# A change to a kernel

A Trainium2 kernel in raw Bass. Each change is traced through the code before it is run; then its result is given, and at the end why.

## The inputs

The reference program's inputs, by name, type and shape:

~~~text
x: float32 [4, 512, 512]
ctx_1024: float32 [4, 512, 256]
L0_attn_Wq: float32 [512, 512]
L0_attn_Wk: float32 [512, 512]
L0_attn_Wv: float32 [512, 512]
L0_attn_Wo: float32 [512, 512]
L0_attn_splat_positions: float32 [16, 8, 32]
L0_attn_splat_directions: float32 [16, 8, 32]
L0_attn_splat_log_scales: float32 [16, 8]
L0_attn_splat_log_amplitudes: float32 [16, 8]
L0_attn_directional_strength: float32 []
L0_attn_gsa_strength: float32 []
L0_xattn_in_proj_w: float32 [512, 256]
L0_xattn_conv_w: float32 [512, 4]
L0_xattn_conv_b: float32 [512]
L0_xattn_x_proj_w: float32 [48, 512]
L0_xattn_dt_proj_w: float32 [512, 16]
L0_xattn_dt_proj_b: float32 [512]
L0_xattn_A_log: float32 [512, 16]
L0_xattn_D: float32 [512]
L0_ffn_w_gate_up: float32 [4096, 512]
L0_ffn_w_proj: float32 [512, 2048]
~~~

## The kernel

This version passes the check below. Parts that the changes do not touch are left out, as marked.

~~~python
from contextlib import ExitStack
import concourse.bass as bass
from concourse import mybir
F32 = mybir.dt.float32
F32R = mybir.dt.float32r
BF16 = mybir.dt.bfloat16
F16 = mybir.dt.float16
ALU = mybir.AluOpType
ACT = mybir.ActivationFunctionType
AX_X = mybir.AxisListType.X
P = 128
B, S, H = 4, 512, 512
NH, D, NS = 16, 32, 8
DM, DI, DS, DR, DC = 256, 512, 16, 16, 4
HID = 4 * H
GS = 64
KT = H // P
KC = DM // P
NG = NH * D // P
HG = P // D
NT = HID // P
NQ = 3 * KT * P // GS
HALVES_EARLY = 9
SCALE = float(D) ** -0.5
LN_EPS = 1e-5
RMS_EPS = 2.0 ** -23
EXP_LN_SET = 6
F_RING = 3
def decoder_layer(nc, x, ctx_in, Wq, Wk, Wv, Wo, pos, dirs, log_scales, log_amps, dir_strength,
                  gsa_strength, in_proj, conv_w, conv_b, x_proj, dt_proj, dt_bias, A_log, D_skip,
                  w_gu, w_proj, out):
    with ExitStack() as stack:
        def sb(name, shape, dt=F32):
            return stack.enter_context(nc.sbuf_tensor(name, shape, dt))
        def sem(name):
            return stack.enter_context(nc.semaphore(name))
        def dram(name, shape, dt=F32):
            return nc.dram_tensor(name, shape, dt, kind="Internal").ap()
# ... lines 39 to 43 left out
        ps = stack.enter_context(nc.psum_tensor("ps", [P, 8, 512], F32))
        W = sb("W", [P, 4, KT, H])
# ... lines 46 to 60 left out
        POSSQ, NPD, NINV, AMP, DIRS, ONEMD, BL, ONEMB = range(8)
        NONEMB, NBL, EPS = 11, 12, 13
        DL = sb("DL", [P, KT, S])
        DU = sb("DU", [P, KT, S])
        YA = sb("YA", [P, KT, S])
        dA = sb("dA", [P, 2, 2, S])
        ST = sb("ST", [P, 2, 2, S])
        BC = sb("BC", [P, 2, 2, S])
        CN = sb("CN", [P, KT, DM])
        XIN = sb("XIN", [P, KT, H])
        X1 = sb("X1", [P, KT, H])
        XA = sb("XA", [P, KT, S])
        V = sb("V", [P, KT, H])
        XHL = V[:, :, :].bitcast(F16).rearrange("p k (z s) -> p z k s", z=2)
        QS = [sb(f"QS{i}", [P, HG, S], F32R) for i in range(2)]
        KS = [sb(f"KS{i}", [P, HG, S], F32R) for i in range(2)]
        HL = QS[1]
        PT = sb("PT", [P, 2, HG, S])
        QKP = PT[:, 1, :, :].bitcast(F32R)
        U = PT[:, 0, :, :]
        XP = PT[:, 1, :, :]
        QAK = sb("QAK", [P, 5, S])
        SG = QAK[:, 0:2, :]
        HT = QAK[:, 2:4, :]
        SQ = QAK[:, 4, :]
        CT = QAK[:, 3:5, :]
        MX = sb("MX", [P, 2, KT, HG])
        BR = sb("BR", [HG, S], F32R)
        RD = sb("RD", [P, S])
        XD = sb("XD", [P, S])
        GU = sb("GU", [P, 2, KT, 2 * P], BF16)
        WP = sb("WP", [P, 2, H], F32R)
        BST = sb("BST", [P, KT, 6])
        MV = sb("MV", [P, KT, 2])
        VE = sb("VE", [P, KT])
        RS = sb("RS", [P, KT])
        KSUM = sb("KSUM", [P, 2])
# ... lines 98 to 105 left out
        s_x, s_fill, s_ev, s_q32, s_hi, s_lo = (sem(n) for n in ("s_x", "s_fill", "s_ev", "s_q32", "s_hi", "s_lo"))
        s_part = [sem(f"s_part{i}") for i in range(2)]
# ... lines 108 to 140 left out
        QW = NQ * GS
# ... lines 142 to 153 left out
        def groups(ap):
            return ap.rearrange("p (g s) -> p g s", s=GS)
        def wide(ap):
            return ap.unsqueeze(2).broadcast_to((P, NQ, GS))
        def since(engine, semaphore, count):
            if type(count) is not int or count > 0:
                engine.wait_ge(semaphore, count)
        block = stack.enter_context(nc.Block())
        def dt_bank(bb, e):
            return ps[:, 4 + e if type(bb) is int and bb == 0 else F_RING, :]
        def half(bb, n, a):
            return 2 * DS * bb + 2 * n + a
        all_halves = [(n, a) for n in range(DS) for a in range(2)]
        early, late = all_halves[:HALVES_EARLY], all_halves[HALVES_EARLY:]
        EARLY_FROM = NT + 1 - HALVES_EARLY
        PROJ_PLACES = (*range(4, 11), 12, 14)
        def tile_halves(t):
            return early[t - EARLY_FROM:t - EARLY_FROM + 1] if t >= EARLY_FROM else []
        def places(first):
            return range(4 * KT) if first else PROJ_PLACES
        def todo(first):
            return early + late if first else late
        def vector_adds(i, first):
            return i < (3 * KT if first else 6)
        def fill_halves(r, first):
            return [todo(first)[places(first).index(r)]] if r in places(first) else []
        def slot_halves(j, first):
            rest = todo(first)[len(places(first)):]
            upto = [len(rest) * share // 14 for share in (0, 3, 6, 9, 12, 14)]
            mine = rest[upto[j]:upto[j + 1]]
            if j == NG:
                return [mine]
            if j < NG - 1:
                third = len(mine) // 3
                return [[], mine[:third], [], mine[third:]]
            return [mine[len(mine) * c // KT:len(mine) * (c + 1) // KT] for c in range(KT)]
        X_CHUNK = [[4, 8, 12, 16, 16]] + [[0, 4, 10, 16, 16]] * (NG - 2)
        X_AHEAD = X_CHUNK[0][0]
        ROWS1 = (2, 3, 0, 1)
        UNITS = ((0, 0), (1, 0), (0, 1), (1, 1), (2, 0), (3, 0), (2, 1), (3, 1))
        FILL_BANKS = (0, 2, 1, 0, 2, 1, 0, 1, 6, 7, 0, 1, 6, 7, 6, 7)
        GU_USES = NT // 2
        @block.sync
        def _(sp):
            def load_small():
                n = 0
                for dst, src in (
                    (in_nat, in_proj.rearrange("(e p) d -> p e d", p=P)),
# ... lines 202 to 218 left out
            def load_x(b):
                since(sp, s_r1, KT * b)
                sp.dma_start(XIN[:, :, :], x[b].rearrange("(r p) c -> p r c", p=P)).then_inc(s_x, 16)
            def load_ctx(bb):
                since(sp, s_ct, KC * bb)
                sp.dma_start(CN[:, :, :], ctx_in[bb].rearrange("(r p) c -> p r c", p=P)).then_inc(s_cn, 16)
            def load_bc(bb, n):
                if type(bb) is not int or bb > 0 or n >= 2:
                    sp.wait_ge(s_prod, half(bb, n - 2, 1) + 1)
                sp.wait_ge(s_bcw, 16 * bb + 16)
                rows = bc_rows[bb].rearrange("(z n) s -> z n s", z=2)[:, n, :]
                sp.dma_start(BC[:, n % 2, :, :], rows.partition_broadcast(P)).then_inc(s_bc[n % 2], 16)
            def store_bc(bb):
                sp.wait_ge(s_xdc, bb + 1)
                sp.dma_start(bc_rows[bb], XD[DR:DR + 2 * DS, :]).then_inc(s_bcw, 16)
            def load_stack(b, j):
                i = j % 2
                if j >= 2:
                    sp.wait_ge(s_s, 2 * KT * NG * b + 2 * KT * (j - 1))
                else:
                    sp.wait_ge(s_part[j], 32 * KT * b + 64)
                for r, (zq, zk) in enumerate(((0, 0), (0, 1), (1, 0))):
                    for z, dst, part in ((0, QS[i], zq), (1, KS[i], zk)):
                        src = qk_parts[b, z, part, P * j:P * j + P, :].rearrange("(h p) s -> p h s", p=D)
                        sp.dma_start(dst[D * r:D * r + D, :, :].bitcast(F32), src).then_inc(s_stack[i], 16)
            def load_next_bc(b, halves):
                for n, a in halves:
                    if a == 0 and n + 1 < DS:
                        load_bc(b, n + 1)
            def attention_phase(b, last=False):
# ... lines 249 to 253 left out
                for u, (j, z) in enumerate(UNITS):
                    sp.wait_ge(s_hi, 2 * NG * b + u + 1)
                    sp.dma_start(qk_parts[b, z, 0, P * j:P * j + P, :], QKP[:, u % 2, :].bitcast(F32)).then_inc(s_part[u % 2], 16)
                    sp.wait_ge(s_lo, 2 * NG * b + u + 1)
                    sp.dma_start(qk_parts[b, z, 1, P * j:P * j + P, :], QKP[:, 2 + u % 2, :].bitcast(F32)).then_inc(s_part[u % 2], 16)
                    if u in (2, 3):
                        load_stack(b, j)
# ... lines 261 to 286 left out
            def load_weights(t, a):
                since(sp, s_wb, t - 1)
                w = wt[a].rearrange("p (m k c) -> p m k c", m=3, k=KT)
                for m in range(2):
                    sp.dma_start(wt[a][:, m * H:(m + 1) * H], w_gu[bass.ds(t * P + m * HID, P), :]).then_inc(s_wt[a], 16)
                sp.dma_start(w[:, 2, :, :], w_proj.rearrange("(k p) c -> p k c", p=P)[:, :, bass.ds(t * P, P)]).then_inc(s_wt[a], 16)
            def store_weights(t):
                sp.wait_ge(s_wev, 2 * t + 1)
                sp.dma_start(gu_tiles[t], GUo[:, :]).then_inc(s_wst[0], 16)
                sp.wait_ge(s_wev, 2 * t + 2)
                sp.dma_start(proj_tiles[t], WPo.bitcast(F32)).then_inc(s_wst[1], 16)
# ... lines 298 to 307 left out
            def weight_pair(i, last):
                for a in range(2):
                    t = 2 * i + a
                    if not last:
                        load_weights(t + 2, a)
                    if type(t) is not int or t > 0:
                        store_weights(t - 1)
# ... lines 315 to 334 left out
            sp.wait_ge(s_out, 16 * KT * B)
        @block.gpsimd
        def _(pool):
            def dBu(bb, n, a):
                g = half(bb, n, a)
                pool.wait_ge(s_du, bb + 1)
                pool.wait_ge(s_bc[n % 2], 16 * (DS // 2) * bb + 16 * (n // 2 + 1))
                if type(bb) is not int or bb > 0 or n > 0:
                    pool.wait_ge(s_yacc, g - 1)
                nc.gpsimd.tensor_tensor(ST[:, a, :, :], DU[:, 2 * a:2 * a + 2, :],
                                        BC[:, n % 2, 0:1, :].broadcast_to((P, 2, S)), ALU.mult).then_inc(s_dBu, 1)
            def rstd(b, k):
                for i, r in enumerate(ROWS1 if k == 0 else range(KT)):
                    pool.wait_ge(s_ve, 3 * KT * b + KT * k + i + 1)
                    nc.gpsimd.tensor_tensor(RS[:, r:r + 1], VE[:, r:r + 1], mhalf[:, r:r + 1], ALU.pow).then_inc(s_rs, 1)
            def add_y(bb, n, a):
                g = half(bb, n, a)
                pool.wait_ge(s_prod, g + 1)
                if type(bb) is not int or g > 0:
                    pool.wait_ge(s_yacc, g)
                if n == 0 and a == 0:
                    pool.wait_ge(s_ya, KT * (bb + 1))
                ya = YA[:, 2 * a:2 * a + 2, :]
                nc.gpsimd.tensor_tensor(ya, ya, ST[:, a, :, :], ALU.add).then_inc(s_yacc, 1)
            def attention_phase(b):
                first = type(b) is int and b == 0
                halves = todo(first)
                def half_step(n, a):
                    i = halves.index((n, a))
                    dBu(b, n, a)
                    if i > 0 and not vector_adds(i - 1, first):
                        add_y(b, *halves[i - 1])
                for r in range(4 * KT):
                    u = r - 2 * KT
                    if u >= 0:
                        pool.wait_ge(s_hi, 2 * NG * b + u + 1)
                        if u >= 2:
                            pool.wait_ge(s_part[u % 2], 32 * KT * b + 32 * (u // 2))
                        nc.gpsimd.tensor_tensor(QKP[:, 2 + u % 2, :], PT[:, 0, u % 2, :], QKP[:, u % 2, :].bitcast(F32),
                                                ALU.subtract).then_inc(s_lo, 1)
                    for n, a in fill_halves(r, first):
                        half_step(n, a)
                for z in range(2):
                    pool.wait_ge(s_dist, 2 * b + z + 1)
                    pool.wait_ge(s_pj2, 2 * b + z + 1)
                    nc.gpsimd.tensor_tensor(X1[:, 2 * z + 1, :], X1[:, 2 * z, :], X1[:, 2 * z + 1, :], ALU.subtract).then_inc(s_perp, 1)
                for j in range(NG + 1):
                    for chunk in slot_halves(j, first):
                        for n, a in chunk:
                            half_step(n, a)
                add_y(b, *halves[-1])
                rstd(b, 0)
            def ffn_phase(b, last):
                rstd(b, 1)
                for t in range(NT):
                    if not last:
                        for n, a in tile_halves(t):
                            dBu(b + 1, n, a)
                    pool.wait_ge(s_h, NT * b + t + 1)
                    if t > 0:
                        pool.wait_ge(s_acc, NT * b + t)
                    dst = RD[:, :] if t == 0 else SQ
                    nc.gpsimd.tensor_tensor(dst, HT[:, t % 2, :], HT[:, t % 2, :], ALU.mult).then_inc(s_sq, 1)
                    pool.wait_ge(s_sq, NT * b + t + 1)
                    if t == 0:
                        pool.sem_inc(s_acc, 1)
                    else:
                        nc.gpsimd.tensor_tensor(RD[:, :], RD[:, :], SQ, ALU.add).then_inc(s_acc, 1)
                if not last:
                    for n, a in tile_halves(NT):
                        dBu(b + 1, n, a)
                pool.wait_ge(s_ms, b + 1)
                nc.gpsimd.tensor_tensor(RS[:, :], VE[:, :], mhalf[:, :], ALU.pow).then_inc(s_inv, 1)
                rstd(b, 2)
            made = [0]
            def link(ins):
                made[0] += 1
                ins.then_inc(s_pool, 1)
                pool.wait_ge(s_pool, made[0])
            for buf in (xpT[:, :, :], dtT[:, :], ident[:, :], ones_bd[:, :], pos_bd[:, :, :], dir_bd[:, :, :]):
                link(nc.gpsimd.memset(buf, 0.0))
# ... lines 416 to 426 left out
            nc.gpsimd.affine_select(out=head_mask[:, :, :], in_=head_mask[:, :, :], compare_op=ALU.is_ge, fill=0.0,
                                    base=NS - 1, pattern=[[NS, NH], [0, D]], channel_multiplier=-1).then_inc(s_const, 1)
            nc.gpsimd.tensor_copy(identb[:, :], ident[:, :]).then_inc(s_const, 1)
            def weight_pair(i, last):
                for a in range(2):
                    t = 2 * i + a
                    pool.wait_ge(s_qc, 7 * t + 7)
                    nc.gpsimd.tensor_tensor(wq_[a], wb[a], wq_[a], ALU.add).then_inc(s_qr, 1)
            for i in range(3):
                weight_pair(i, False)
# ... lines 437 to 449 left out
        def _(act):
            def exp_dA(bb, n, a):
                g = half(bb, n, a)
                act.wait_ge(s_dl, bb + 1)
                if type(bb) is not int or bb > 0 or n > 0:
                    act.wait_ge(s_scan, g - 1)
                for e in range(2):
                    last = nc.scalar.activation(dA[:, a, e, 1:S], DL[:, 2 * a + e, 1:S], ACT.Exp,
                                                scale=Aneg[:, 2 * a + e, n:n + 1])
                last.then_inc(s_dA, 1)
            def prep_context(bb):
                for k in range(KC):
                    act.wait_ge(s_ct, KC * bb + k + 1)
                    nc.scalar.copy(CT[:, k, :], ps[:, 4 + k, :]).then_inc(s_ctc, 1)
            def prep_in(bb, e):
                act.wait_ge(s_ip, KT * bb + e + 1)
                bank = ps[:, 4 + (2 + e) % 4, :]
                nc.scalar.copy(XP[:, e, :], bank).then_inc(s_xp, 1)
                nc.scalar.activation(U[:, e, :], bank, ACT.Identity, bias=chan[:, 0, e:e + 1],
                                     scale=convw[:, e, DC - 1:DC]).then_inc(s_xp, 1)
            def prep_u(bb, e):
                act.wait_ge(s_cv, 3 * KT * bb + 3 * (e + 1))
                nc.scalar.activation(U[:, e, :], U[:, e, :], ACT.Silu).then_inc(s_u, 1)
            def prep_xd(bb):
                act.wait_ge(s_xd, bb + 1)
                since(act, s_bcw, 16 * bb)
                nc.scalar.copy(XD[:, :], ps[:, F_RING, :]).then_inc(s_xdc, 1)
            def prep_abs(bb, e):
                act.wait_ge(s_dt, KT * bb + e + 1)
                if e == 0 and (type(bb) is not int or bb > 0):
                    since(act, s_dA, 2 * DS * bb)
                nc.scalar.activation(DL[:, e, :], dt_bank(bb, e), ACT.Abs, bias=chan[:, 1, e:e + 1]).then_inc(s_abs, 1)
            def softplus_exp(bb):
                act.wait_ge(s_abs, KT * bb + KT)
                nc.scalar.activation(DL[:, :, :], DL[:, :, :], ACT.Exp, scale=-1.0).then_inc(s_spe, 1)
            def softplus_ln(bb):
                act.wait_ge(s_spe, bb + 1)
                nc.scalar.activation(DL[:, :, :], DL[:, :, :], ACT.Ln, bias=1.0).then_inc(s_ln, 1)
            def prep_skip(bb, e):
                act.wait_ge(s_u, KT * bb + e + 1)
                nc.scalar.activation(YA[:, e, :], U[:, e, :], ACT.Copy, scale=chan[:, 2, e:e + 1]).then_inc(s_ya, 1)
            def bias_row(b, j):
                act.wait_ge(s_tm, NG * b + j + 1)
                since(act, s_brd, 16 * NG * b + 16 * j)
                nc.scalar.mul(BR[:, :], ps[0:HG, 0, :], -1.0).then_inc(s_br, 1)
                act.wait_ge(s_br, NG * b + j + 1)
                act.dma_start(QS[j % 2][3 * D:3 * D + 1, :, :].bitcast(F32), BR[:, :].bitcast(F32)).then_inc(s_brd, 16)
            def splat_exps(b):
                for z in range(2):
                    act.wait_ge(s_perp, 2 * b + z + 1)
                    nc.scalar.activation(X1[:, 2 * z, :], X1[:, 2 * z, :], ACT.Exp, scale=par[:, NINV:NINV + 1])
                    nc.scalar.activation(X1[:, 2 * z + 1, :], X1[:, 2 * z + 1, :], ACT.Exp,
                                         scale=par[:, NINV:NINV + 1]).then_inc(s_gexp, 1)
            def load_exp_ln():
                nc.scalar.add_instruction(mybir.InstLoadActFuncSet(
                    name=nc.get_next_instruction_name(), act_func_set_id=EXP_LN_SET))
            def inverse_start(b, j):
                act.wait_ge(s_pv, KT * NG * b + KT * (j + 1))
                nc.scalar.activation(RD[:, :], ps[:, 7, :], ACT.Ln).then_inc(s_lnd, 1)
                act.wait_ge(s_lnd, NG * b + j + 1)
                nc.scalar.activation(RD[:, :], RD[:, :], ACT.Exp, scale=-1.0).then_inc(s_rd, 1)
            def x_transposed(b):
                for r in range(KT):
                    act.wait_ge(s_fill, 4 * KT * b + r + 1)
                    nc.scalar.copy(XA[:, r, :], ps[:, FILL_BANKS[r], :]).then_inc(s_ev, 1)
            def attention_phase(b):
# ... lines 516 to 523 left out
                for u in range(2 * NG):
                    bank = ps[:, FILL_BANKS[2 * KT + u], :]
                    act.wait_ge(s_fill, 4 * KT * b + 2 * KT + u + 1)
                    if u >= 2:
                        act.wait_ge(s_gsa, NG * b + u // 2)
                        act.wait_ge(s_lo, 2 * NG * b + u - 1)
                    nc.scalar.copy(PT[:, 0, u % 2, :], bank)
                    nc.scalar.square(PT[:, 0, 2 + u % 2, :], bank).then_inc(s_q32, 1)
                    if u >= 2:
                        act.wait_ge(s_part[u % 2], 32 * KT * b + 32 * (u // 2))
                    nc.scalar.copy(QKP[:, u % 2, :], bank).then_inc(s_hi, 1)
                    for n, a in fill_halves(2 * KT + u, first):
                        exp_dA(b, n, a)
                bias_row(b, 0)
                for z in range(2):
                    act.wait_ge(s_gsa, NG * (b + 1))
# ... lines 540 to 542 left out
                    nc.scalar.activation(X1[:, 2 * z + 1, :], ps[:, 3 + 2 * z, :], ACT.Square,
                                         bias=par[:, NPD:NPD + 1]).then_inc(s_pj2, 1)
                for j in range(NG):
                    halves = slot_halves(j, first)
                    if j > 0:
                        inverse_start(b, j - 1)
                    for kt in range(KT):
                        for n, a in halves[kt]:
                            exp_dA(b, n, a)
                        for p in range(2):
                            s = 2 * (KT * j + kt) + p
                            act.wait_ge(s_s, 2 * KT * NG * b + s + 1)
                            if KT * j + kt >= 2:
                                act.wait_ge(s_pv, KT * NG * b + KT * j + kt - 1)
                            elif kt == 0:
                                act.wait_ge(s_lo, 2 * NG * (b + 1))
                            else:
                                act.wait_ge(s_part[0], 32 * KT * (b + 1))
                                act.wait_ge(s_part[1], 32 * KT * (b + 1))
                            nc.scalar.activation(PT[:, kt % 2, 2 * p:2 * p + 2, :], ps[:, 2 + 2 * p:4 + 2 * p, :],
                                                 ACT.Exp, scale=SCALE).then_inc(s_exp, 1)
                        if j == 0 and kt == 0:
                            splat_exps(b)
                        if j == NG - 1 and kt == 0:
                            act.wait_ge(s_den, b + 1)
                            nc.scalar.activation(X1[:, 2, :], ps[:, 0, :], ACT.Ln, bias=par[:, EPS:EPS + 1]).then_inc(s_lnden, 1)
                            act.wait_ge(s_lnden, b + 1)
                            nc.scalar.activation(X1[:, 2, :], X1[:, 2, :], ACT.Exp, scale=-1.0).then_inc(s_rden, 1)
                            act.wait_ge(s_kat, b + 1)
                            nc.scalar.copy(QAK[:, 2, :], ps[:, 1, :]).then_inc(s_ka, 1)
                        if j + 1 < NG and kt == KT - 1:
                            bias_row(b, j + 1)
                inverse_start(b, NG - 1)
                for n, a in slot_halves(NG, first)[0]:
                    exp_dA(b, n, a)
            def ffn_phase(b, last):
                if not last:
                    prep_context(b + 1)
                for i, r in enumerate(ROWS1):
                    act.wait_ge(s_lnx, 3 * KT * b + i + 1)
                    nc.scalar.activation(V[:, r, :], X1[:, r, :], ACT.Silu).then_inc(s_z, 1)
# ... lines 584 to 640 left out
            def round_weights(t, a, pair):
                act.wait_ge(s_wt[a], 48 * pair + 48)
                since(act, s_qr, t - 1)
                nc.scalar.copy(wb[a], wt[a]).then_inc(s_wb, 1)
                act.wait_ge(s_wb, t + 1)
                nc.scalar.activation(wab[a], wb[a], ACT.Abs)
                nc.scalar.sign(wsg[a], wb[a]).then_inc(s_wabs, 1)
            def weights_out(t, a):
                act.wait_ge(s_wtr, t + 1)
                since(act, s_wst[0], 16 * t)
                src = ps[:, a, :].bitcast(BF16).rearrange("p (m k c) -> p k m c", m=2, k=KT)
                nc.scalar.copy(GUo[:, :].rearrange("p (k m c) -> p k m c", m=2, k=KT), src).then_inc(s_wev, 1)
                since(act, s_wst[1], 16 * t)
                nc.scalar.copy(WPo, ps[:, 2, :].bitcast(BF16)[:, 0:H]).then_inc(s_wev, 1)
            def weight_pair(i, last):
                for a in range(2):
                    t = 2 * i + a
                    if a == 0 or not last:
                        round_weights(t + 1, 1 - a, i + a)
                    if type(t) is not int or t > 0:
                        weights_out(t - 1, 1 - a)
# ... lines 662 to 693 left out
        def _(dve):
            def scan_half(bb, n, a):
                g = half(bb, n, a)
                st = ST[:, a, :, :]
                flat = st.rearrange("p e s -> p (e s)")
                dve.wait_ge(s_dA, g + 1)
                dve.wait_ge(s_dBu, g + 1)
                nc.vector.tensor_tensor_scan(flat, dA[:, a, :, :].rearrange("p e s -> p (e s)"), flat, 0.0,
                                             ALU.mult, ALU.add).then_inc(s_scan, 1)
                dve.wait_ge(s_scan, g + 1)
                nc.vector.tensor_tensor(st, st, BC[:, n % 2, 1:2, :].broadcast_to((P, 2, S)), ALU.mult).then_inc(s_prod, 1)
            def add_y(bb, n, a):
                g = half(bb, n, a)
                st = ST[:, a, :, :]
                dve.wait_ge(s_prod, g + 1)
                if n == 0 and a == 0:
                    dve.wait_ge(s_ya, KT * (bb + 1))
                ya = YA[:, 2 * a:2 * a + 2, :]
                nc.vector.tensor_tensor(ya, ya, st, ALU.add).then_inc(s_yacc, 1)
            def conv(bb, e):
                for k in range(DC - 2, -1, -1):
                    s = DC - 1 - k
                    n = 3 * KT * bb + 3 * e + s - 1
                    dve.wait_ge(s_xp, 2 * KT * bb + 2 * (e + 1))
                    since(dve, s_cv, n)
                    nc.vector.scalar_tensor_tensor(out=U[:, e, s:S], in0=XP[:, e, 0:S - s], scalar=convw[:, e, k:k + 1],
                                                   in1=U[:, e, s:S], op0=ALU.mult, op1=ALU.add).then_inc(s_cv, 1)
            def relu_dt(bb, e):
                dve.wait_ge(s_abs, KT * bb + e + 1)
                nc.vector.tensor_scalar(DU[:, e, :], dt_bank(bb, e), chan[:, 1, e:e + 1], 0.0, ALU.add, ALU.max).then_inc(s_rel, 1)
            def softplus_end(bb):
                dve.wait_ge(s_ln, bb + 1)
                dve.wait_ge(s_rel, KT * bb + KT)
                nc.vector.tensor_tensor(DL[:, :, :], DL[:, :, :], DU[:, :, :], ALU.add).then_inc(s_dl, 1)
                dve.wait_ge(s_dl, bb + 1)
                dve.wait_ge(s_u, KT * bb + KT)
                nc.vector.tensor_tensor(DU[:, :, :], DL[:, :, :], U, ALU.mult).then_inc(s_du, 1)
            def layernorm(b, k, add, split=None):
                base = 3 * KT * b + KT * k
                rows = ROWS1 if k == 0 else range(KT)
                for i in range(KT + 1):
# ... lines 735 to 744 left out
                    if i > 0:
                        r = rows[i - 1]
                        dve.wait_ge(s_rs, base + i)
                        nc.vector.tensor_scalar(X1[:, r, :], X1[:, r, :], MV[:, r, 0:1], RS[:, r:r + 1],
                                                ALU.subtract, ALU.mult).then_inc(s_lnx, 1)
                    if i > 1 and split:
                        split(i - 2)
            def max_tiles(b, j, lo, hi):
                for i in range(lo, hi):
                    n = 16 * j + i
                    h, qt = i // KT, i % KT
                    dve.wait_ge(s_xs, 16 * NG * b + n + 1)
                    nc.vector.tensor_reduce(MX[:, j % 2, qt, h:h + 1], ps[:, n % 2, :], AX_X, ALU.max).then_inc(s_mx, 1)
            def normalise(b, j):
                dr, vr = X1[:, 0, :], X1[:, 1, :]
                dve.wait_ge(s_rd, NG * b + j + 1)
                nc.vector.tensor_tensor(dr, ps[:, 7, :], RD[:, :], ALU.mult)
                nc.vector.scalar_tensor_tensor(out=vr, in0=ps[:, 6, :], scalar=par[:, NONEMB:NONEMB + 1],
                                               in1=RD[:, :], op0=ALU.mult, op1=ALU.mult).then_inc(s_nrm, 1)
                dve.wait_ge(s_nrm, NG * b + j + 1)
                nc.vector.scalar_tensor_tensor(out=XA[:, j, :], in0=dr, scalar=2.0, in1=vr,
                                               op0=ALU.subtract, op1=ALU.mult).then_inc(s_wrd, 1)
            def splat_affinities(b):
                for z in range(2):
                    dve.wait_ge(s_gexp, 2 * b + z + 1)
                    nc.vector.tensor_scalar(X1[:, 2 * z + 1, :], X1[:, 2 * z + 1, :], 1.0, par[:, DIRS:DIRS + 1],
                                            ALU.min, ALU.mult).then_inc(s_gdir, 1)
                for z in range(2):
                    dve.wait_ge(s_gdir, 2 * b + z + 1)
                    nc.vector.scalar_tensor_tensor(out=QAK[:, z, :], in0=X1[:, 2 * z, :], scalar=par[:, ONEMD:ONEMD + 1],
                                                   in1=X1[:, 2 * z + 1, :], op0=ALU.mult, op1=ALU.add).then_inc(s_aff, 1)
            def splat_weights(b):
                dve.wait_ge(s_aff, 2 * b + 2)
                nc.vector.reduce_sum(KSUM[:, 0:1], QAK[:, 1, :], AX_X).then_inc(s_kvm, 1)
                dve.wait_ge(s_kvm, 4 * b + 1)
                nc.vector.tensor_scalar(KSUM[:, 1:2], KSUM[:, 0:1], par[:, AMP:AMP + 1], None, ALU.mult).then_inc(s_kvm, 1)
                dve.wait_ge(s_kvm, 4 * b + 2)
                nc.vector.tensor_scalar(QAK[:, 4, 0:P].rearrange("p (h n) -> p h n", n=NS), head_mask[:, :, 0:NS],
                                        KSUM[:, 1:2], None, ALU.mult).then_inc(s_kvm, 1)
            def splat_normalise(b):
                dr = X1[:, 3, :]
                dve.wait_ge(s_rden, b + 1)
                nc.vector.scalar_tensor_tensor(out=dr, in0=ps[:, 0, :], scalar=par[:, EPS:EPS + 1], in1=X1[:, 2, :],
                                               op0=ALU.add, op1=ALU.mult)
                nc.vector.tensor_tensor(X1[:, 2, :], QAK[:, 0, :], X1[:, 2, :], ALU.mult).then_inc(s_qr0, 1)
                dve.wait_ge(s_qr0, 2 * b + 1)
                nc.vector.scalar_tensor_tensor(out=QAK[:, 0, :], in0=dr, scalar=2.0, in1=X1[:, 2, :],
                                               op0=ALU.subtract, op1=ALU.mult).then_inc(s_qr0, 1)
            def splat_kv(b):
                mask = head_mask[:, :, :].rearrange("p h d -> p (h d)")
                dve.wait_ge(s_kv, b + 1)
                nc.vector.scalar_tensor_tensor(out=QAK[:, 3, :], in0=ps[:, 1, :], scalar=par[:, AMP:AMP + 1], in1=mask,
                                               op0=ALU.mult, op1=ALU.mult).then_inc(s_kvm, 1)
            def add_splat(b, j):
                dve.wait_ge(s_wrd, NG * b + j + 1)
                dve.wait_ge(s_num, NG * b + j + 1)
                nc.vector.scalar_tensor_tensor(out=XA[:, j, :], in0=ps[:, j % 2, :], scalar=par[:, NBL:NBL + 1],
                                               in1=XA[:, j, :], op0=ALU.mult, op1=ALU.add).then_inc(s_at, 1)
            def attention_phase(b):
                first = type(b) is int and b == 0
                def fill_half(r):
                    for n, a in fill_halves(r, first):
                        scan_half(b, n, a)
                        if vector_adds(todo(first).index((n, a)), first):
                            add_y(b, n, a)
                for r in range(2 * KT):
                    fill_half(r)
                for u in range(2 * NG):
                    if u >= NG:
                        max_tiles(b, 0, 4 * (u - NG), 4 * (u - NG) + 4)
                    fill_half(2 * KT + u)
                max_tiles(b, 1, 0, X_AHEAD)
                for j in range(NG):
                    halves = slot_halves(j, first)
                    for c in range(KT):
                        if j + 1 < NG:
                            max_tiles(b, j + 1, X_CHUNK[j][c], X_CHUNK[j][c + 1])
                        if j > 0 and c == 0:
                            normalise(b, j - 1)
# ... lines 824 to 841 left out
                def add(r):
                    dve.wait_ge(s_op, KT * b + ROWS1.index(r) + 1)
                    nc.vector.tensor_tensor(X1[:, r, :], ps[:, r, :], XIN[:, r, :], ALU.add).then_inc(s_r1, 1)
                layernorm(b, 0, add)
            def ffn_phase(b, last):
# ... lines 847 to 850 left out
                def add_y_rows(r):
                    dve.wait_ge(s_yt, KT * b + r + 1)
                    nc.vector.tensor_tensor(X1[:, r, :], ps[:, r, :], X1[:, r, :], ALU.add).then_inc(s_r2, 1)
                def low_part(r):
                    rows = slice(r * P, (r + 1) * P)
                    dve.wait_ge(s_xh, KT * b + r + 1)
                    nc.vector.tensor_tensor(XHL[:, 1, :, rows], ps[:, r, :].rearrange("p (k c) -> p k c", k=KT),
                                            XHL[:, 0, :, rows], ALU.subtract).then_inc(s_xl, 1)
                layernorm(b, 1, add_y_rows, low_part)
                low_part(KT - 1)
# ... lines 861 to 863 left out
                for t in range(NT + 1):
                    if t > 0:
                        dve.wait_ge(s_hh, NT * b + t)
                        nc.vector.tensor_tensor(HL[:, 2 + (t - 1) % 2, :], HT[:, (t - 1) % 2, :],
                                                HL[:, (t - 1) % 2, :].bitcast(F32), ALU.subtract).then_inc(s_hl, 1)
                    if t < NT:
                        dve.wait_ge(s_sg, NT * b + t + 1)
# ... lines 871 to 892 left out
                def add_ffn(r):
                    nc.vector.scalar_tensor_tensor(out=X1[:, r, :], in0=ps[:, 4 + r, :], scalar=RS[:, r:r + 1],
                                                   in1=X1[:, r, :], op0=ALU.mult, op1=ALU.add).then_inc(s_r3, 1)
                layernorm(b, 2, add_ffn)
            chain = [0]
            def link(ins):
                chain[0] += 1
                ins.then_inc(s_setup, 1)
                dve.wait_ge(s_setup, chain[0])
# ... lines 902 to 948 left out
            def weight_pair(i, last):
                for a in range(2):
# ... lines 951 to 967 left out
                    dve.wait_ge(s_qc, n + 6)
                    nc.vector.tensor_tensor(wq_[a], wq_[a], wb[a], ALU.subtract).then_inc(s_qc, 1)
            weight_pair(0, False)
            for e in range(KT):
# ... lines 972 to 989 left out
        def _(pe):
            mm = nc.tensor.matmul
            def prep_context(bb):
                pe.wait_ge(s_cn, 16 * bb + 16)
                for k in range(KC):
                    for r in range(KT):
                        last = nc.tensor.transpose(ps[:, 4 + k, r * P:(r + 1) * P], CN[:, r, k * P:(k + 1) * P], ident[:, :])
                    last.then_inc(s_ct, 1)
            def prep_in(bb, e):
                if e == 0:
                    pe.wait_ge(s_ctc, KC * bb + KC)
                for k in range(KC):
                    last = mm(ps[:, 4 + (2 + e) % 4, :], inT[:, k, e * P:(e + 1) * P], CT[:, k, :],
                              start=(k == 0), stop=(k == KC - 1))
                last.then_inc(s_ip, 1)
            def prep_xd(bb):
                pe.wait_ge(s_u, KT * bb + KT)
                for e in range(KT):
                    last = mm(ps[:, F_RING, :], xpT[:, e, :], U[:, e, :], start=(e == 0), stop=(e == KT - 1))
                last.then_inc(s_xd, 1)
            def prep_dt(bb, e):
                pe.wait_ge(s_xdc, bb + 1)
                if type(bb) is not int or bb > 0:
                    pe.wait_ge(s_abs, KT * bb + e)
                    pe.wait_ge(s_rel, KT * bb + e)
                mm(dt_bank(bb, e), dtT[:, e * P:(e + 1) * P], XD[:, :], start=True, stop=True).then_inc(s_dt, 1)
            def max_scores(b, j, lo, hi):
                i = j % 2
                if lo == 0 and hi > 0:
                    pe.wait_ge(s_stack[i], 96 * (2 * b + j // 2 + 1))
                if lo == 0 and j == 0:
                    pe.wait_ge(s_hi, 2 * NG * b + 4)
                for m in range(lo, hi):
                    n = 16 * j + m
                    h, qt = m // KT, m % KT
                    if n >= 2:
                        pe.wait_ge(s_mx, 16 * NG * b + n - 1)
                    if j > 0 and m == 0:
                        since(pe, s_br, NG * b + j)
                    mm(ps[:, n % 2, :], QS[i][0:3 * D, h, qt * P:(qt + 1) * P], KS[i][0:3 * D, h, :],
                       start=True, stop=True).then_inc(s_xs, 1)
            def transpose_max(b, j):
                pe.wait_ge(s_mx, 16 * NG * b + 16 * (j + 1))
                for qt in range(KT):
                    last = nc.tensor.transpose(ps[0:HG, 0, qt * P:(qt + 1) * P], MX[:, j % 2, qt, :], ident[:, :])
                last.then_inc(s_tm, 1)
            def values(b, j, kt, bank):
                if bank == 6:
                    pe.wait_ge(s_exp, 2 * KT * NG * b + 2 * (KT * j + kt) + 2)
                    if kt == 0:
                        since(pe, s_nrm, NG * b + j)
                for h in range(HG):
                    w = V[:, kt, (HG * j + h) * D:(HG * j + h + 1) * D] if bank == 6 else ones[:, :]
                    last = mm(ps[D * h:D * h + D, bank, :], w, PT[:, kt % 2, h, :], start=(kt == 0), stop=(kt == KT - 1),
                              tile_position=(0, D * h))
                if bank == 7:
                    last.then_inc(s_pv, 1)
            def splat_products(b, pair):
                pe.wait_ge(s_q32, 2 * NG * b + 2 * pair + 2)
                for step in range(3):
                    for u in (2 * pair, 2 * pair + 1):
                        j, z = UNITS[u]
                        rows = slice(D * j, D * j + D)
                        tile = dict(tile_position=(0, D * j))
                        q32, sq = PT[:, 0, u % 2, :], PT[:, 0, 2 + u % 2, :]
                        if step == 0:
                            mm(ps[rows, 2 + 2 * z, :], ones_bd[:, :], sq, start=True, stop=False, **tile)
                        if step == 1:
                            mm(ps[rows, 2 + 2 * z, :], pos_bd[:, j, :], q32, start=False, stop=True, **tile)
                        if step == 2:
                            last = mm(ps[rows, 3 + 2 * z, :], dir_bd[:, j, :], q32, start=True, stop=True, **tile)
                last.then_inc(s_gsa, 1)
            def bank_free(b, r):
                before = [q for q in range(r) if FILL_BANKS[q] == FILL_BANKS[r]]
                if before and before[-1] < 2 * KT:
                    pe.wait_ge(s_ev, 2 * KT * b + before[-1] + 1)
                elif before:
                    pe.wait_ge(s_hi, 2 * NG * b + before[-1] - 2 * KT + 1)
            def x_transposed(b):
                pe.wait_ge(s_x, 16 * b + 16)
                for r in range(KT):
                    if r < 2:
                        since(pe, s_sg, NT * b)
                    else:
                        since(pe, s_h, NT * b)
                    bank_free(b, r)
                    for k in range(KT):
                        last = nc.tensor.transpose(ps[:, FILL_BANKS[r], k * P:(k + 1) * P],
                                                   XIN[:, k, r * P:(r + 1) * P], ident[:, :])
                    last.then_inc(s_fill, 1)
            def attention_phase(b, last_batch=False):
                for r in range(KT, 4 * KT):
                    bank = ps[:, FILL_BANKS[r], :]
                    if r == 2 * KT:
                        since(pe, s_r3, KT * b)
                    bank_free(b, r)
                    if r == KT:
                        pe.wait_ge(s_ev, 2 * KT * b + KT)
                    for k in range(KT):
                        if r < 2 * KT:
                            t = r - KT
                            last = mm(bank, XA[:, k, t * P:(t + 1) * P], W[:, 2, k, :], start=(k == 0), stop=(k == KT - 1))
                        else:
                            j, z = UNITS[r - 2 * KT]
                            last = mm(bank, W[:, z, k, j * P:(j + 1) * P], XA[:, k, :], start=(k == 0), stop=(k == KT - 1))
                    last.then_inc(s_fill, 1)
                    tile = 4 * (r - 3 * KT)
                    if r >= 3 * KT:
                        max_scores(b, 0, tile, tile + 2)
                    if r >= 2 * KT + 2 and r % 2 == 0:
                        splat_products(b, (r - 2 * KT) // 2 - 1)
                    if r >= 3 * KT:
                        max_scores(b, 0, tile + 2, tile + 4)
                transpose_max(b, 0)
                splat_products(b, NG - 1)
                max_scores(b, 1, 0, X_AHEAD)
                for j in range(NG):
                    i = j % 2
                    for kt in range(KT):
                        tiles = X_CHUNK[j][kt:kt + 2] if j + 1 < NG else (0, 0)
                        cuts = [min(tiles[0] + n, tiles[1]) for n in (0, 2, 4, 6)] + [tiles[1]]
                        for p in range(2):
                            s = 2 * (KT * j + kt) + p
                            if s < 2:
                                pe.wait_ge(s_dist, 2 * (b + 1))
                                pe.wait_ge(s_pj2, 2 * (b + 1))
                            else:
                                pe.wait_ge(s_exp, 2 * KT * NG * b + s - 1)
                            if kt == 0:
                                pe.wait_ge(s_brd, 16 * NG * b + 16 * (j + 1))
                            for h in (2 * p, 2 * p + 1):
                                last = mm(ps[:, 2 + h, :], KS[i][0:3 * D + 1, h, kt * P:(kt + 1) * P],
                                          QS[i][0:3 * D + 1, h, :], start=True, stop=True)
                            last.then_inc(s_s, 1)
                            max_scores(b, j + 1, cuts[p], cuts[p + 1])
                        if j == NG - 1 and kt == 0:
                            pe.wait_ge(s_br, NG * (b + 1))
                            pe.wait_ge(s_kvm, 4 * b + 3)
                            mm(ps[:, 0, :], QAK[:, 4, 0:P], QAK[:, 0, :], start=True, stop=True).then_inc(s_den, 1)
                            for k in range(KT):
                                last = nc.tensor.transpose(ps[:, 1, k * P:(k + 1) * P], QAK[:, 1, k * P:(k + 1) * P], ident[:, :])
                            last.then_inc(s_kat, 1)
                        if j == NG - 1 and kt == 1:
                            pe.wait_ge(s_ka, b + 1)
                            for k in range(KT):
                                last = mm(ps[:, 1, :], QAK[:, 2, k * P:(k + 1) * P], V[:, k, :], start=(k == 0), stop=(k == KT - 1))
                            last.then_inc(s_kv, 1)
                        if j + 1 < NG and kt == KT - 1:
                            transpose_max(b, j + 1)
                        for p in range(2):
                            if kt > 0:
                                values(b, j, kt - 1, 6 + p)
                            max_scores(b, j + 1, cuts[2 + p], cuts[3 + p])
                        if j == NG - 1 and kt >= 2:
                            pe.wait_ge(s_kvm, 4 * b + 4)
                            pe.wait_ge(s_qr0, 2 * b + 2)
                            for g in (2 * kt - 4, 2 * kt - 3):
                                if g >= 2:
                                    pe.wait_ge(s_at, NG * b + g - 1)
                                mm(ps[:, g % 2, :], QAK[:, 3, g * P:(g + 1) * P], QAK[:, 0, :], start=True, stop=True).then_inc(s_num, 1)
                    for bank in (6, 7):
                        values(b, j, KT - 1, bank)
                def out_products(r, groups_of_heads):
                    for j in groups_of_heads:
                        last = mm(ps[:, r, :], XA[:, j, r * P:(r + 1) * P], W[:, 3, j, :], start=(j == 0), stop=(j == NG - 1))
                    return last
# ... lines 1156 to 1161 left out
                for r in ROWS1:
                    out_products(r, (NG - 1,) if r in ROWS1[:2] else range(NG)).then_inc(s_op, 1)
            def down(b, t):
                pe.wait_ge(s_hl, NT * b + t + 1)
                pe.wait_ge(s_wp[t % 2], 16 * GU_USES * b + 16 * (t // 2 + 1))
                for r in range(KT):
                    for z in range(2):
                        last = mm(ps[:, 4 + r, :], HL[:, 2 * z + t % 2, r * P:(r + 1) * P], WP[:, t % 2, :],
                                  start=(t == 0 and z == 0), stop=(t == NT - 1 and z == 1))
                last.then_inc(s_dn, 1)
# ... lines 1172 to 1272 left out
N_PAR = 14
SETUP_MAX, SETUP_AMP, SETUP_NORM, SETUP_SPLAT = 2, 5, 9, 32
_INS = ['x', 'ctx_1024', 'L0_attn_Wq', 'L0_attn_Wk', 'L0_attn_Wv', 'L0_attn_Wo', 'L0_attn_splat_positions',
# ... lines 1276 to 1279 left out
def kernel(**inputs):
# ... lines 1281 to 1285 left out
    for name in _INS:
        a = _np.ascontiguousarray(inputs[name])
        arrays[f"in_{name}_dram"] = a
        args.append(nc.dram_tensor(f"in_{name}_dram", a.shape, mybir.dt.from_np(a.dtype), kind="ExternalInput").ap())
    args.append(nc.dram_tensor("out_0_dram", (B, S, H), F32, kind="ExternalOutput").ap())
# ... lines 1291 to 1294 left out
~~~

## The check

Each version is built for the chip and then run in the instruction-level simulator with its race detector on. The run must end, and the outputs must be finite and agree with the reference within bounds. A version can fail by a data race, a semaphore race, a deadlock, NaN or inf, wrong values, a read of memory that it has not written, or a refusal by the build. The simulator fills memory that was never written with NaN and refuses most reads of bytes that still belong to an earlier tile.

## Change 1, to the kernel above

~~~diff
--- before.py
+++ after.py
@@ -166,7 +166,7 @@
         all_halves = [(n, a) for n in range(DS) for a in range(2)]
         early, late = all_halves[:HALVES_EARLY], all_halves[HALVES_EARLY:]
         EARLY_FROM = NT + 1 - HALVES_EARLY
-        PROJ_PLACES = (*range(4, 11), 12, 14)
+        PROJ_PLACES = (*range(4, 13), 14)
         def tile_halves(t):
             return early[t - EARLY_FROM:t - EARLY_FROM + 1] if t >= EARLY_FROM else []
         def places(first):
@@ -189,6 +189,7 @@
             return [mine[len(mine) * c // KT:len(mine) * (c + 1) // KT] for c in range(KT)]
         X_CHUNK = [[4, 8, 12, 16, 16]] + [[0, 4, 10, 16, 16]] * (NG - 2)
         X_AHEAD = X_CHUNK[0][0]
+        X_FIRST = [0, 0, 5, 10, 16]
         ROWS1 = (2, 3, 0, 1)
         UNITS = ((0, 0), (1, 0), (0, 1), (1, 1), (2, 0), (3, 0), (2, 1), (3, 1))
         FILL_BANKS = (0, 2, 1, 0, 2, 1, 0, 1, 6, 7, 0, 1, 6, 7, 6, 7)
@@ -364,16 +365,19 @@
                     dBu(b, n, a)
                     if i > 0 and not vector_adds(i - 1, first):
                         add_y(b, *halves[i - 1])
+                def low_part(u):
+                    pool.wait_ge(s_hi, 2 * NG * b + u + 1)
+                    if u >= 2:
+                        pool.wait_ge(s_part[u % 2], 32 * KT * b + 32 * (u // 2))
+                    nc.gpsimd.tensor_tensor(QKP[:, 2 + u % 2, :], PT[:, 0, u % 2, :], QKP[:, u % 2, :].bitcast(F32),
+                                            ALU.subtract).then_inc(s_lo, 1)
                 for r in range(4 * KT):
-                    u = r - 2 * KT
-                    if u >= 0:
-                        pool.wait_ge(s_hi, 2 * NG * b + u + 1)
-                        if u >= 2:
-                            pool.wait_ge(s_part[u % 2], 32 * KT * b + 32 * (u // 2))
-                        nc.gpsimd.tensor_tensor(QKP[:, 2 + u % 2, :], PT[:, 0, u % 2, :], QKP[:, u % 2, :].bitcast(F32),
-                                                ALU.subtract).then_inc(s_lo, 1)
+                    if 2 * KT <= r < 3 * KT:
+                        low_part(r - 2 * KT)
                     for n, a in fill_halves(r, first):
                         half_step(n, a)
+                    if r >= 3 * KT:
+                        low_part(r - 2 * KT)
                 for z in range(2):
                     pool.wait_ge(s_dist, 2 * b + z + 1)
                     pool.wait_ge(s_pj2, 2 * b + z + 1)
@@ -549,6 +553,8 @@
                     for kt in range(KT):
                         for n, a in halves[kt]:
                             exp_dA(b, n, a)
+                        if j + 1 < NG and kt == KT - 1:
+                            bias_row(b, j + 1)
                         for p in range(2):
                             s = 2 * (KT * j + kt) + p
                             act.wait_ge(s_s, 2 * KT * NG * b + s + 1)
@@ -570,8 +576,6 @@
                             nc.scalar.activation(X1[:, 2, :], X1[:, 2, :], ACT.Exp, scale=-1.0).then_inc(s_rden, 1)
                             act.wait_ge(s_kat, b + 1)
                             nc.scalar.copy(QAK[:, 2, :], ps[:, 1, :]).then_inc(s_ka, 1)
-                        if j + 1 < NG and kt == KT - 1:
-                            bias_row(b, j + 1)
                 inverse_start(b, NG - 1)
                 for n, a in slot_halves(NG, first)[0]:
                     exp_dA(b, n, a)
@@ -811,7 +815,7 @@
                     fill_half(r)
                 for u in range(2 * NG):
                     if u >= NG:
-                        max_tiles(b, 0, 4 * (u - NG), 4 * (u - NG) + 4)
+                        max_tiles(b, 0, X_FIRST[u - NG], X_FIRST[u - NG + 1])
                     fill_half(2 * KT + u)
                 max_tiles(b, 1, 0, X_AHEAD)
                 for j in range(NG):
@@ -1085,7 +1089,11 @@
                     bank_free(b, r)
                     if r == KT:
                         pe.wait_ge(s_ev, 2 * KT * b + KT)
+                    lo, hi = X_FIRST[r - 3 * KT:r - 3 * KT + 2] if r >= 3 * KT else (0, 0)
+                    cuts = [min(lo + n, hi) for n in (0, 2, 4)] + [hi]
                     for k in range(KT):
+                        if k == KT // 2:
+                            max_scores(b, 0, cuts[0], cuts[1])
                         if r < 2 * KT:
                             t = r - KT
                             last = mm(bank, XA[:, k, t * P:(t + 1) * P], W[:, 2, k, :], start=(k == 0), stop=(k == KT - 1))
@@ -1093,13 +1101,10 @@
                             j, z = UNITS[r - 2 * KT]
                             last = mm(bank, W[:, z, k, j * P:(j + 1) * P], XA[:, k, :], start=(k == 0), stop=(k == KT - 1))
                     last.then_inc(s_fill, 1)
-                    tile = 4 * (r - 3 * KT)
-                    if r >= 3 * KT:
-                        max_scores(b, 0, tile, tile + 2)
+                    max_scores(b, 0, cuts[1], cuts[2])
                     if r >= 2 * KT + 2 and r % 2 == 0:
                         splat_products(b, (r - 2 * KT) // 2 - 1)
-                    if r >= 3 * KT:
-                        max_scores(b, 0, tile + 2, tile + 4)
+                    max_scores(b, 0, cuts[2], cuts[3])
                 transpose_max(b, 0)
                 splat_products(b, NG - 1)
                 max_scores(b, 1, 0, X_AHEAD)
@@ -1134,12 +1139,12 @@
                             for k in range(KT):
                                 last = mm(ps[:, 1, :], QAK[:, 2, k * P:(k + 1) * P], V[:, k, :], start=(k == 0), stop=(k == KT - 1))
                             last.then_inc(s_kv, 1)
-                        if j + 1 < NG and kt == KT - 1:
-                            transpose_max(b, j + 1)
                         for p in range(2):
                             if kt > 0:
                                 values(b, j, kt - 1, 6 + p)
                             max_scores(b, j + 1, cuts[2 + p], cuts[3 + p])
+                        if j + 1 < NG and kt == KT - 2:
+                            transpose_max(b, j + 1)
                         if j == NG - 1 and kt >= 2:
                             pe.wait_ge(s_kvm, 4 * b + 4)
                             pe.wait_ge(s_qr0, 2 * b + 2)
~~~

### Trace

1. Hunks in the diff's order.
 - `PROJ_PLACES` goes from 9 entries to 10: 4..12 and 14. It feeds `fill_halves` and `slot_halves` when `first` is false.
 - `X_FIRST = [0, 0, 5, 10, 16]` is new: cut points of the 16 score tiles of head group 0 over r = 12..15.
 - GpSimd: `low_part(u)` becomes a helper; for r >= 12 it follows `half_step` (QKP, s_hi, s_part, s_lo).
 - ScalarE: `bias_row(b, j + 1)` moves ahead of the exps of kt = 3 (BR, PSUM bank 0, s_tm, s_br, s_brd).
 - VectorE: `max_tiles(b, 0, ...)` uses X_FIRST (MX, banks 0 and 1, s_xs, s_mx).
 - TensorE fill loop: `lo, hi` and `cuts` per r; `max_scores` is called inside the k loop and twice after it, for every r from 4 to 15 (banks 0 and 1, s_stack, s_hi, s_mx, s_xs).
 - TensorE group loop: `transpose_max(b, j + 1)` moves from kt = 3, before the values, to kt = 2, after them (bank 0, s_tm).

2. PROJ_PLACES. For b > 0, `late` has 32 - 9 = 23 halves. Ten take places, so `rest` has 13 and `upto` = [0, 2, 5, 8, 11, 13]. Slot 0 has 2 halves, third = 0, chunks `[], [], [], two`. Slot NG gets the last 2. GpSimd, ScalarE and VectorE all use these helpers, so their half sequences stay equal; `vector_adds` still splits at 6 on both adding engines. The count comes out at 23 and every half has one place.

3. GpSimd reorder, checked for a cycle. At r = 13 with b = 0, `half_step` runs dBu(13), which needs s_yacc >= 12 (halves 0..11, added by VectorE), then `add_y` of half 12, which needs VectorE's half at r = 12. VectorE reaches that after `max_tiles(b, 0, 0, 0)`, an empty loop. ScalarE's unit 5 needs s_lo >= 8b+4, given by unit 3, which still precedes. At r = 14, `add_y` of half 13 needs VectorE to finish tiles 0..4, which TensorE issues at r = 13 once s_stack[0] is full. That load rests on units 0 and 2, whose low parts are not moved. Taken alone, this move makes no cycle.

4. X_FIRST shares. r = 12: (0, 0); r = 13: (0, 5); r = 14: (5, 10); r = 15: (10, 16). VectorE takes the same ranges at u = 4..7, so s_xs and s_mx reach 16 on both sides. Cuts at r = 13 are [0, 2, 4, 5]; at r = 15 [10, 12, 14, 16]. No tile is lost or doubled.

5. The r < 12 trips of the TensorE loop. The changed line is
 `lo, hi = X_FIRST[r - 3 * KT:r - 3 * KT + 2] if r >= 3 * KT else (0, 0)`.
 With KT = 4, the first trip is r = 4: lo = hi = 0, `cuts = [0, 0, 0, 0]`. At k == 2 the code calls `max_scores(b, 0, 0, 0)`. Does a call on an empty range emit nothing?

6. The body of `max_scores`, printed whole. `if lo == 0 and hi > 0:` is false, so the s_stack wait is skipped. The next test is
 `if lo == 0 and j == 0:` followed by `pe.wait_ge(s_hi, 2 * NG * b + 4)`.
 It has no `hi > 0`. With lo = 0 and j = 0 it is true, so TensorE emits a wait although the tile loop is empty. For b = 0 the wait is s_hi >= 4, placed in the middle of the projection of r = 4, after its k = 0 and k = 1 matmuls.

7. Who raises s_hi? The printed increment is ScalarE's `nc.scalar.copy(QKP[:, u % 2, :], bank).then_inc(s_hi, 1)`, once per u in `range(2 * NG)`, eight per batch. The consumers' counts, such as `2 * NG * b + u + 1` in `low_part` and in the SP stores, fit exactly eight per batch. ScalarE at u = 0 first waits `s_fill, 4 * KT * b + 2 * KT + u + 1` = 9 for b = 0.

8. Who raises s_fill to 9? `x_transposed` on TensorE increments it once for each r = 0..3, giving 4. The loop's `last.then_inc(s_fill, 1)` gives 5 at r = 4 and 9 at r = 8. But that increment at r = 4 hangs on the k = 3 matmul, which lies behind the s_hi wait in TensorE's own stream. s_fill therefore stays at 4. ScalarE's unit 0 waits for 9, s_hi stays at 0, and TensorE waits for 4. The cycle is TensorE -> s_hi -> ScalarE -> s_fill -> TensorE.

9. Could anything break it? Some lines of ScalarE's `attention_phase` are left out, just before the u loop. An extra s_hi increment there would let GpSimd's `low_part(0)` and the SP store of QKP run before QKP is written, against their counts, so the printed counts leave no room for it. Starting values do not help: batch b waits for 8b + 4, and batch 0 begins from 0. In the version before, `max_scores(b, 0, tile, tile + 2)` stood under `if r >= 3 * KT`, so the same wait came only after r = 12's s_fill, when units 0..3 could already proceed. That removed guard is what kept it harmless.

10. `transpose_max` move. For j = 1 the chunk at kt = 2 is (10, 16), so all 16 tiles are issued by the end of kt = 2, and `s_mx, 16*NG*b + 16*(j+2)` orders the transpose behind VectorE's last read of bank 0. For j = 0, tiles end at `X_CHUNK[0][3]` = 16 too. VectorE emits those maxima in c <= 2. Nothing wrong appears here.

11. `bias_row` move. ScalarE waits s_tm for j + 1, which TensorE now raises after kt = 2's values. Those need exps of kt <= 1 only, all earlier on ScalarE. The bank 0 copy precedes s_br, and TensorE's next-group tile 0 waits on s_br. No cycle comes from this move.

12. Weighing. The moves of steps 2, 3, 4, 10 and 11 hold in the printed lines. Steps 5 to 9 give a wait that cannot be met on any schedule, in the first batch at r = 4, before any score tile is reached. The forecast is a hang: TensorE stops on s_hi and ScalarE on s_fill, with the other engines stopping behind them.

Verdict before the run: it deadlocks (chance of passing: 2 in 100).

### Result

The version deadlocked.

~~~text
DeadlockException: Deadlock detected!
simulate(): machine quiescent with 15 timeline(s) still parked — deadlock:
  Core 0: ACT waits for PE, PE waits for ACT.
  The program has branches, so an instruction said to be still to come may never run.
  Core 0: ACT is stuck at I-2523 (TensorCopy, kernel.py:525): s_fill (Sem120) is 4 and must be >= 5. PE I-7177 (Matmult, kernel.py:1099) would add 1, but comes 1 instruction after I-7176, where PE is stuck; 43 more instructions would add to it.
  Core 0: PE is stuck at I-7176 (Matmult, kernel.py:1099): s_hi (Sem123) is 0 and must be >= 4. ACT I-2549 (TensorCopy, kernel.py:538) would add 1, but comes 18 instructions after I-2523, where ACT is stuck; 23 more instructions would add to it.
  Core 0: DVE is stuck at I-4577 (EventSemaphore, just before kernel.py:705): s_dA (Sem210) is 4 and must be >= 5. ACT I-2527 (Activation, kernel.py:461) would add 1, but comes 3 instructions after I-2523, where ACT is stuck; 91 more instructions would add to it.
  Core 0: SP is stuck at I-258 (EventSemaphore, just before kernel.py:231): s_prod (Sem213) is 4 and must be >= 6. DVE I-4580 (TensorTensor, kernel.py:708) would add 1, but comes 2 instructions after I-4577, where DVE is s
~~~

## Trying a fix

Steps 5 to 8 found this wait: PE holds s_hi at 0, needing 4. Only the ACT end differs: it already parks at kernel.py:525, s_fill 4 needing 5, before unit 0's wait for 9. An empty range must emit no wait, so the helper's test needs `hi > 0`.

~~~diff
--- before.py
+++ after.py
@@ -1022,5 +1022,5 @@
                 if lo == 0 and hi > 0:
                     pe.wait_ge(s_stack[i], 96 * (2 * b + j // 2 + 1))
-                if lo == 0 and j == 0:
+                if lo == 0 and hi > 0 and j == 0:
                     pe.wait_ge(s_hi, 2 * NG * b + 4)
                 for m in range(lo, hi):
~~~

Empty calls at r = 4 to 12 now emit nothing, so s_fill can reach 12 and units 0 to 3 can raise s_hi to 4. The first nonempty call, (0, 2) at r = 13, still waits before banks 0 and 1 are overwritten. The risk is a second fault in the moved low parts, tile shares or bias rows, or in left-out code; their printed counts and order show no cycle. Chance of passing: 88 in 100.

The patched version passed the check.

The patched version passed; it was not run on a chip. The patch cures the fault: an empty range emits no s_hi wait, while tiles (0, 2) at r = 13 keep theirs. It gives up nothing of the change. Guarding the calls with `if r >= 3 * KT:` would be another place, though r = 12's empty call would then still wait. That wait could be met, since units 0 to 3 need no fill later than r = 11's, so the try's "An empty range must emit no wait" asks more than this fault needs. The run does not test the moved low parts, tile shares or bias rows each alone.

## Why change 1 failed

A wait must not need an increment that rests on a later instruction of its own engine. A call with an empty range is no exception: it emits every wait whose test does not ask for a tile. Before the change, the first call stood behind r = 12's s_fill. A chip (not run) would hang too: the Trainium skill's page on debugging hangs lists an unsatisfiable set of semaphore waits as a cause.

The trace in hindsight. The verdict before the run was right, by the right cause: step 6 decided it.

Step 8 is false about where ScalarE parks: "ScalarE's unit 0 waits for 9". That wait stands in the code but is never reached; ACT stops earlier, in a copy among the left-out lines. The values it gives for s_fill and s_hi are both confirmed.

Step 9 reasoned about left-out lines from the consumers' counts. The message bears it out: s_hi is still 0, and the next increment lies behind ACT's stop. The counts of steps 2 and 4 hold, and the patched version keeps the moves of steps 3, 10 and 11.

To carry over. When a helper that waits before its loop is newly called with empty ranges or from an earlier place, evaluate each of its wait conditions for the empty range, and check that the awaited increment does not depend on a later instruction of the same engine.
